# A change to a kernel

A Trainium2 kernel in raw Bass. Each change is traced through the code before it is run; then its result is given, and at the end why.

## The inputs

From the reference program:

~~~python
kernel_name = 'mk_gnn_ffn_d1_gnn_r8_944a0f'
~~~

The reference program's inputs, by name, type and shape:

~~~text
x: float32 [1250, 512]
src: int32 [40000]
dst: int32 [40000]
L0_gnn_W1: float32 [512, 256]
L0_gnn_b1: float32 [256]
L0_gnn_W2: float32 [256, 512]
L0_gnn_b2: float32 [512]
L0_ffn_W_gate: float32 [512, 8]
L0_ffn_b_gate: float32 [8]
L0_ffn_W_thr: float32 [512, 1]
L0_ffn_b_thr: float32 [1]
L0_ffn_W_exp: float32 [8, 512, 512]
L0_ffn_b_exp: float32 [8, 512]
~~~

## The kernel

This version passes the check below. Parts that the changes do not touch are left out, as marked.

~~~python
from contextlib import ExitStack
import concourse.bass as bass
from concourse import mybir
ALU = mybir.AluOpType
ACT = mybir.ActivationFunctionType
AX_X = mybir.AxisListType.X
F32 = mybir.dt.float32
F16 = mybir.dt.float16
I32 = mybir.dt.int32
I16 = mybir.dt.int16
ds = bass.ds
LN_EPS = 1e-5
MAX_THRESHOLD = 0.25
WSCALE = 64.0
def gnn_moe(nc, x, src, dst, W1, b1, W2, b2, Wg, bg, Wt, bt, We, be, out):
    N, D = x.shape
    C = W1.shape[1]
    NE = src.shape[0]
    EXP = We.shape[0]
    TILES = 10
    R = N // TILES
    KD = D // 128
    KC = C // 128
    EP = 125
    GJ = 4
    ROWS = NE // (EP * GJ)
    CH = ROWS * GJ
    WIN = 12
    HI = 10
    LO = 125
    SW = HI * LO
    POS = WIN * HI
    SEG = 126
    SEGS = 2
    HOT = SEGS * SEG
    REC = 2 * SEGS
    SHIFT = 128 - SEG
    NG = 54
    NV = 2 * NG
    CAP = 6
    RINGS = 5
    LAG = 5
    SUM_LAG = 7
    FIXED = ((1, 2, (6, 6)), (2, 1, (4, 4)), (3, 1, (6,)), (4, 1, (5,)), (5, 1, (4,)))
    LOOP = ((1, (5, 5), 0), (2, (4, 4), 0), (3, (6,), 11), (4, (5,), 9), (5, (4,), 7), (10, (6,), 5), (13, (5,), 4),
            (30, (4,), 3), (NG - 1, (3,), 2), (NG, (2,), 0))
    FRONT = max(behind for g, parts, behind in LOOP)
    PADS = max(n * sum(parts) for end, n, parts in FIXED) + 2 * max(sum(parts) + behind for g, parts, behind in LOOP)
    CHUNKS = FRONT + CH + PADS
    WORD = 4096
    ROUND = 12582912.0
    G1 = EXP + 1
    BANK = 512
# ... lines 54 to 57 left out
    with ExitStack() as ctx:
        def sb(name, shape, dt=F32):
            return ctx.enter_context(nc.sbuf_tensor(name, shape, dt))
        def sem(name):
            return ctx.enter_context(nc.semaphore(name))
        ps_g = ctx.enter_context(nc.psum_tensor("ps_g", [128, 5 * BANK], F32))
        ps_w = [ctx.enter_context(nc.psum_tensor(f"ps_w{i}", [128, BANK], F32)) for i in range(2)]
        ps_a = ctx.enter_context(nc.psum_tensor("ps_a", [128, BANK], F32))
        g_view = ps_g[:, 0:KC * SW].rearrange("p (c s) -> p c s", c=KC)
        RING = 4
# ... lines 68 to 71 left out
        YS = len(ps_y)
        ps_first = ps_exp + [ps_w[0][0:R, :], ps_a[0:R, :], ps_w[1][0:R, :]]
        FIRST_AT = (0, 1, 2, 3, 4, 5, 6, 0, 1, 4)
        FILL_AT = TILES - RING
        PAIRS = TILES // 2
        UNITS = PAIRS * (EXP - 1)
        H = D // 2
        ps_y4 = [ps_g[:, 4 * BANK:5 * BANK], ps_g[:, 3 * BANK:4 * BANK], ps_a[:, :], ps_w[1][:, :]]
        ps_x3 = [ps_g[:, 2 * BANK:3 * BANK], ps_g[:, 0:BANK], ps_g[:, BANK:2 * BANK]]
        Y_AFTER = (1, 4, 6, 7)
        X_AFTER = (3, 8, 9)
        ps_spare = ps_w[0]
        BLOCKS = 7
# ... lines 85 to 89 left out
        TABLE = (NV - 4) * POS + SEG
        PIECE = 700
        PIECES = -(-TABLE // PIECE)
        PIECES_AHEAD = 5
# ... lines 94 to 103 left out
        ones = sb("ones", [128, 128])
# ... lines 105 to 139 left out
        HOTS = 8
# ... lines 141 to 147 left out
        XTS = 4
        x_t_all = sb("x_t", [128, 2 * 4 * 2 * 128])
        x_t = [x_t_all[:, i * KD * R:(i + 1) * KD * R].rearrange("p (k t) -> p k t", k=KD) for i in range(XTS)]
        r_all = sb("r_sb", [128, TILES * C])
        r_sb = r_all[0:R, :].rearrange("p (t c) -> p t c", t=TILES)
        counts = [sb(f"counts{i}", [128, 2 * LO]) for i in range(RINGS)]
        late = sb("late", [128, 4 * SW])
        a_t = [late[0:R, i * SW:(i + 1) * SW] for i in range(3)]
        a_sum = late[0:R, 3 * SW:4 * SW]
# ... lines 157 to 161 left out
        g_sb = early[:, :].rearrange("p (c s) -> p c s", c=KC)
        KB = 3 * EXP
# ... lines 164 to 170 left out
        W_GROUPS = ((0, 4), (4, 8), (8, TILES))
# ... lines 172 to 174 left out
        S_SLOTS = 3
# ... lines 176 to 208 left out
        wg_in, bg_in, be_in = sem("wg_in"), sem("bg_in"), sem("be_in")
        we_in = [sem(f"we_in{i}") for i in range(2)]
        const_base, const_ready = sem("const_base"), sem("const_ready")
        places_ready, pads_ready = sem("places_ready"), sem("pads_ready")
        self_base, self_ready = sem("self_base"), sem("self_ready")
        keys_placed = sem("keys_placed")
        prep, keys_ready = sem("prep"), sem("keys_ready")
        keys_turned, hits_ready, hits_turned = sem("keys_turned"), sem("hits_ready"), sem("hits_turned")
        rows_ready, row_step = sem("rows_ready"), sem("row_step")
        ends_ready, wrows_ready, wtab_ready = sem("ends_ready"), sem("wrows_ready"), sem("wtab_ready")
        ln1_mean, ln1_squares, ln1_std, ln1_rstd = sem("ln1_mean"), sem("ln1_squares"), sem("ln1_std"), sem("ln1_rstd")
        w1_mean, w1_ready = sem("w1_mean"), sem("w1_ready")
        r_scaled, b1_ready, b2_done, b2_ready = sem("r_scaled"), sem("b1_ready"), sem("b2_done"), sem("b2_ready")
        x_turned, x_t_ready = sem("x_turned"), sem("x_t_ready")
        r_done, r_ready = sem("r_done"), sem("r_ready")
        hot_ready = [sem(f"hot_ready{p}") for p in range(2)]
        hot_used = sem("hot_used")
        win_done, win_out = sem("win_done"), sem("win_out")
        win_moved = [sem(f"win_moved{q}") for q in range(RINGS)]
        pool_moved = [sem(f"pool_moved{q}") for q in range(RINGS)]
        a_summed = sem("a_summed")
        g_done = sem("g_done")
        we_hi_done, we_lo_done = sem("we_hi_done"), sem("we_lo_done")
        wg_hi_done, wg_lo_done = sem("wg_hi_done"), sem("wg_lo_done")
        deg_done, deg_ready = sem("deg_done"), sem("deg_ready")
        g_out, y_done, xb_ready, x1_ready = sem("g_out"), sem("y_done"), sem("xb_ready"), sem("x1_ready")
        ln2_stats, ln2_mv, ln2_std, ln2_rstd = sem("ln2_stats"), sem("ln2_mv"), sem("ln2_std"), sem("ln2_rstd")
        ln2_shift = sem("ln2_shift")
        xn2_ready, xn2_turned, xhi_ready, xlo_ready = sem("xn2_ready"), sem("xn2_turned"), sem("xhi_ready"), sem("xlo_ready")
        gate_done, gate_step, exps_ready = sem("gate_done"), sem("gate_step"), sem("exps_ready")
        logits_ready = sem("logits_ready")
        weight_ready = sem("weight_ready")
        exp_done, acc_step = sem("exp_done"), sem("acc_step")
        bias_added, out_sent = sem("bias_added"), sem("out_sent")
        xt_ready, s_pads, s_added, s_hi_done, s_lo_done = (sem("xt_ready"), sem("s_pads"), sem("s_added"), sem("s_hi_done"),
                                                           sem("s_lo_done"))
        t_added, wb_hi_done, wb_lo_done = sem("t_added"), sem("wb_hi_done"), sem("wb_lo_done")
        product_done = sem("product_done")
        mask_ready, be_hi_done, be_ready, bias_zeroed = sem("mask_ready"), sem("be_hi_done"), sem("be_ready"), sem("bias_zeroed")
        w_hi_done, w_3_ready, w_turned, w_t_ready, bias_done = (sem("w_hi_done"), sem("w_3_ready"), sem("w_turned"),
                                                                sem("w_t_ready"), sem("bias_done"))
        ln1_warm = sem("ln1_warm")
        CONSTS = 9
        SLOTS = TILES
        SLOT_STEPS = 2
        SLOTTED = 13
        RSTD_AT = {1: 0, 4: 1, 8: 2, 12: 3, 16: 4}
        MOMENTS_AHEAD = 4
        POOL_MOVES = 8
        LATE_PIECES = 14
        turn_bank = [ps_g[:, (3 + k) * BANK:(4 + k) * BANK] for k in range(2)]
        r_bank = [ps_g[0:R, (1 + k) * BANK:(1 + k) * BANK + C] for k in range(2)]
        mean_bank = ps_g[:, 2 * BANK:2 * BANK + C]
        G_PARTS = ((0, 1), (1, 5), (5, TILES))
        SUMS_AT = {9: 0, 10: 1, 11: 2}
        tokens = [slice(i * R, (i + 1) * R) for i in range(TILES)]
        def windows_of(g):
            return (2 * g,) if g in (0, 1, NG - 1) else (2 * g, 2 * g + 1)
        def row_of(v):
            return WIN * (v // 2) if v < 4 else WIN * (v - 2)
        def fixed_of(g):
            n, parts = next(((n, parts) for end, n, parts in FIXED if g < end), (0, ()))
            return n, tuple((s, m) for s in range(len(windows_of(g))) for m in parts)
        def loop_of(g):
            parts = next(parts for end, parts, behind in LOOP if g < end)
            return tuple((s, m) for s in range(len(windows_of(g))) for m in parts)
        def size_of(parts):
            return sum(m for s, m in parts if s == 0)
        def stage_of(g):
            return g + sum(n for end, n, parts in FIXED if end <= g)
        def last_step_of(g):
            return g + sum(n for end, n, parts in FIXED if end <= g + 1)
        def hot_at(stage, p):
            return 2 * (stage % 4) + p
        def group_rows(fill, *rows):
            a = 0
            for end, parts, behind in LOOP:
                n, ahead = sum(parts), fixed_of(a)[0] * size_of(fixed_of(a)[1])
                value_of = {"add_a": (n - 1) / 2.0 - CH - ahead, "add_b": (n - 1) / 2.0 - CH - ahead - behind, "first_b": float(behind),
                            "inv": 1.0 / n, "size": float(n * REC * WORD), "base": float((FRONT + CH + ahead) * REC * (WORD + 1))}
                for row, name in rows:
                    fill(row, value_of[name], a, end)
                a = end
        def behind_of(g):
            return next(behind for end, parts, behind in LOOP if g < end)
        def table_part(g):
            return -(-(row_of(windows_of(g)[-1]) * HI + SEG) // PIECE)
        MOVES, MOVED, MOVED_BY, LAST = [], [], {}, {}
        total, total_pool = [0] * RINGS, [0] * RINGS
        MOVED_POOL, MOVED_POOL_BY = [], {}
# ... lines 299 to 316 left out
        def by_pool(g, s):
            return s == 1 and g >= POOL_MOVES
        def move(eng, g, strip, begun):
            q = g % RINGS
            landed = pool_moved[q] if by_pool(g, strip) else win_moved[q]
            for s, a, z, tile, at in MOVES[g]:
                if s == strip:
                    if tile > begun[0]:
                        begun[0] = tile
                        eng.wait_ge(g_done, tile - 2)
                        eng.wait_ge(a_summed, max(tile - 3, 1))
                    eng.dma_start(a_t[tile % 3][at:at + z - a, :].rearrange("p (h l) -> p h l", h=HI),
                                  counts[q][SHIFT + a * HI:SHIFT + z * HI, s * LO:(s + 1) * LO]).then_inc(landed, 16)
        def moved(eng, tile):
            for q in range(RINGS):
                eng.wait_ge(win_moved[q], MOVED_BY[tile][q])
                if MOVED_POOL_BY[tile][q]:
                    eng.wait_ge(pool_moved[q], MOVED_POOL_BY[tile][q])
        PRODUCT, READ = {}, {}
# ... lines 336 to 342 left out
        def expert_of(u):
            return 1 + u // PAIRS
        block = ctx.enter_context(nc.Block())
        @block.sync
        def _(sp):
# ... lines 348 to 354 left out
            sp.dma_start(b1_all[:, :], b1.partition_broadcast(R)).then_inc(b1_in, 16)
            sp.dma_start(b1_col[:, :], b1.rearrange("(c p) -> p c", p=128), allow_slow_non_contiguous=True).then_inc(b1_in, 16)
            def load_expert(e):
                sp.dma_start(stage[e % 2][:, :].rearrange("p (k f) -> p k f", k=KD),
                             We[e, :, :].rearrange("(k p) f -> p k f", p=128)).then_inc(we_in[e % 2], 16)
# ... lines 360 to 362 left out
            sp.dma_start(wg_sb[:, :, EXP:G1], Wt.rearrange("(k p) c -> p k c", p=128),
                         allow_slow_non_contiguous=True).then_inc(wg_in, 16)
            sp.dma_start(bg_sb[:, 0:EXP], bg.partition_broadcast(R)).then_inc(bg_in, 16)
            sp.dma_start(bg_sb[:, EXP:G1], bt.partition_broadcast(R)).then_inc(bg_in, 16)
# ... lines 367 to 388 left out
        def _(pool):
            nc.gpsimd.memset(ident[:, :], 0.0).then_inc(const_base, 1)
            nc.gpsimd.memset(ones[:, :], 1.0).then_inc(const_ready, 1)
            nc.gpsimd.memset(eps[:, :], LN_EPS).then_inc(const_ready, 1)
            nc.gpsimd.iota(base_row[:, 0:4], pattern=[[WIN, 2], [2 * N, 2]], base=0, channel_multiplier=0,
                           allow_small_or_imprecise_dtypes=True).then_inc(const_ready, 1)
            nc.gpsimd.iota(base_row[:, 4:NV], pattern=[[WIN, NV - 4]], base=2 * WIN, channel_multiplier=0,
                           allow_small_or_imprecise_dtypes=True).then_inc(const_ready, 1)
            nc.gpsimd.iota(last_row[:, 0:4], pattern=[[WIN, 2], [2 * N, 2]], base=WIN - 1, channel_multiplier=0,
                           allow_small_or_imprecise_dtypes=True).then_inc(const_ready, 1)
            nc.gpsimd.iota(last_row[:, 4:NV], pattern=[[WIN, NV - 4]], base=3 * WIN - 1, channel_multiplier=0,
                           allow_small_or_imprecise_dtypes=True).then_inc(const_ready, 1)
            nc.gpsimd.iota(places_all[:, 0:PIECE], pattern=[[1, PIECE]], base=0, channel_multiplier=0,
                           allow_small_or_imprecise_dtypes=True).then_inc(places_ready, 1)
            nc.gpsimd.iota(piece_base[:, :], pattern=[[PIECE, PIECES]], base=0, channel_multiplier=0,
                           allow_small_or_imprecise_dtypes=True).then_inc(places_ready, 1)
            nc.gpsimd.iota(c_up[:, :], pattern=[[1, GJ]], base=1, channel_multiplier=GJ,
                           allow_small_or_imprecise_dtypes=True).then_inc(const_ready, 1)
            nc.gpsimd.iota(c_down[:, :], pattern=[[-1, GJ]], base=CH, channel_multiplier=-GJ,
                           allow_small_or_imprecise_dtypes=True).then_inc(const_ready, 1)
            pool.wait_ge(const_base, 1)
            nc.gpsimd.affine_select(out=ident[:, :], in_=ident[:, :], compare_op=ALU.not_equal, fill=1.0,
# ... lines 411 to 413 left out
            def fill(row, value, a, z):
                nc.gpsimd.memset(row[:, a:z], value).then_inc(rows_ready, 1)
# ... lines 416 to 423 left out
            def block_sums(e):
                w = stage[e % 2][:, :].rearrange("p (k f) -> p k f", k=KD)
                b11, b12, b21, b22 = w[:, 0:2, 0:H], w[:, 0:2, H:D], w[:, 2:4, 0:H], w[:, 2:4, H:D]
                pool.wait_ge(we_in[e % 2], 16 * (e // 2 + 1))
                pool.wait_ge(wb_lo_done, BLOCKS * (e - 1))
                nc.gpsimd.tensor_tensor(t_sum[:, T1 - T1, :, :], b12, b11, ALU.subtract).then_inc(t_added, 1)
                nc.gpsimd.tensor_tensor(t_sum[:, T3 - T1, :, :], b22, b12, ALU.subtract).then_inc(t_added, 1)
                pool.wait_ge(t_added, 4 * (e - 1) + 1)
                nc.gpsimd.tensor_tensor(t_sum[:, T2 - T1, :, :], b22, t_sum[:, T1 - T1, :, :], ALU.subtract).then_inc(t_added, 1)
                pool.wait_ge(t_added, 4 * (e - 1) + 3)
                nc.gpsimd.tensor_tensor(t_sum[:, T4 - T1, :, :], b21, t_sum[:, T2 - T1, :, :], ALU.subtract).then_inc(t_added, 1)
# ... lines 435 to 465 left out
        def _(act):
            def load_rest(k, a, z):
                act.dma_start(x_sb[112:R, a:z, :], x.rearrange("(t p) d -> p t d", p=R)[112:R, a:z, :]).then_inc(x_rest[k], 16)
            act.wait_ge(const_ready, 2)
            nc.scalar.activation(std1[:, 0:1], eps[0:R, :], ACT.Sqrt).then_inc(ln1_warm, 1)
            def moments(i):
                act.wait_ge(x_in[i // 2], 16)
                act.wait_ge(x_rest[min(i // 2, 1)], 16)
                nc.scalar.activation(moment_out[:, :], x_sb[:, i, :], ACT.Copy, scale=-1.0 / D,
                                     accum_out=minus_mean1[:, i:i + 1]).then_inc(ln1_mean, 1)
                act.wait_ge(ln1_mean, i + 1)
                nc.scalar.activation(moment_out[:, :], x_sb[:, i, :], ACT.Square, bias=minus_mean1[:, i:i + 1], scale=1.0,
                                     accum_out=squares1[:, i:i + 1]).then_inc(ln1_squares, 1)
                act.wait_ge(ln1_squares, i + 1)
                nc.scalar.activation(std1[:, i:i + 1], squares1[:, i:i + 1], ACT.Sqrt, bias=eps[0:R, :], scale=1.0 / D).then_inc(ln1_std, 1)
            def turned(i):
                act.wait_ge(x_turned, i + 1)
                if i >= XTS:
                    act.wait_ge(r_done, i - XTS + 1)
                nc.scalar.activation(x_t[i % XTS][:, :, :], turn_bank[i % 2].rearrange("p (k t) -> p k t", k=KD)[:, :, 0:R],
                                     ACT.Copy).then_inc(x_t_ready, 1)
            def rectified(i):
                act.wait_ge(r_done, i + 1)
                act.wait_ge(ln1_rstd, i // 2 + 1)
                nc.scalar.activation(r_sb[:, i, :], r_bank[i % 2], ACT.Copy, scale=rstd1[:, i:i + 1]).then_inc(r_scaled, 1)
            def block_out(g):
                q = g % RINGS
                if g >= RINGS:
                    act.wait_ge(win_moved[q], MOVED[g - RINGS])
                    if MOVED_POOL[g - RINGS]:
                        act.wait_ge(pool_moved[q], MOVED_POOL[g - RINGS])
                act.wait_ge(win_done, g + 1)
                cols = LO * len(windows_of(g))
                nc.scalar.activation(counts[q][:, 0:cols], ps_w[g % 2][:, 0:cols], ACT.Copy).then_inc(win_out, 1)
            def table(k):
                a, z = k * PIECE, min((k + 1) * PIECE, TABLE)
                nc.scalar.activation(places_all[:, a:z], places_all[:, 0:z - a], ACT.Identity, bias=piece_base[:, k:k + 1],
                                     scale=1.0).then_inc(places_ready, 1)
            def bias_sides():
                act.wait_ge(b1_in, 32)
                nc.scalar.activation(b1_all[:, :], b1_all[:, :], ACT.Copy, scale=-1.0).then_inc(b1_ready, 1)
                for c in range(KC):
                    nc.scalar.activation(b1_wide[:, c, :], ones[:, 0:R], ACT.Copy, scale=b1_col[:, c:c + 1]).then_inc(b1_ready, 1)
            load_rest(0, 0, 2)
            load_rest(1, 2, TILES)
# ... lines 511 to 515 left out
            for a in (0, WIN):
                at = LO if a == 0 else 2 * LO + WIN
                nc.scalar.activation(self_lo[0:2 * WIN, at:at + WIN], ident[0:2 * WIN, a:a + WIN], ACT.Copy).then_inc(self_ready, 1)
            key_view = keys[:, FRONT * REC:(FRONT + CH) * REC].rearrange("p (c t) -> p c t", t=REC)
            act.wait_ge(keys_turned, 1)
            nc.scalar.activation(key_view[:, :, 0:2], ps_w[0][0:EP, 0:CH].unsqueeze(2).broadcast_to([EP, CH, 2]),
                                 ACT.Copy).then_inc(keys_placed, 1)
            moments(0)
            act.wait_ge(keys_turned, 2)
            nc.scalar.activation(key_view[:, :, 2:REC], ps_w[1][0:EP, 0:CH].unsqueeze(2).broadcast_to([EP, CH, 2]),
                                 ACT.Copy).then_inc(keys_placed, 1)
            turned(0)
            turned(1)
# ... lines 529 to 548 left out
            def high_blocks(e, n):
                w = stage[e % 2][:, :].rearrange("p (k f) -> p k f", k=KD)
                hi = wb_hi[e % 2]
                if n == 0:
# ... lines 553 to 555 left out
                    if e > 2:
                        act.wait_ge(product_done, PRODUCT["P4", PAIRS * (e - 2) - 1])
                    nc.scalar.activation(hi[:, B11, :, :], w[:, 0:2, 0:H], ACT.Copy, scale=WSCALE).then_inc(wb_hi_done, 1)
                if n == 1:
                    nc.scalar.activation(hi[:, B21:B22 + 1, :, :].rearrange("p q k f -> p k q f"),
                                         w[:, 2:4, :].rearrange("p k (q f) -> p k q f", q=2), ACT.Copy, scale=WSCALE).then_inc(wb_hi_done, 1)
                if n == 2 and e > 1:
                    act.wait_ge(t_added, 4 * e)
                    nc.scalar.activation(hi[:, T1:T4 + 1, :, :], t_sum[:, :, :, :], ACT.Copy, scale=WSCALE).then_inc(wb_hi_done, 1)
                if n >= 2 and e == 1:
                    a = T1 + 2 * (n - 2)
                    act.wait_ge(t_added, 4)
                    nc.scalar.activation(hi[:, a:a + 2, :, :], t_sum[:, a - T1:a - T1 + 2, :, :], ACT.Copy,
                                         scale=WSCALE).then_inc(wb_hi_done, 1)
            pieces_done = 1 + PIECES_AHEAD + MOMENTS_AHEAD
            first_out = 1 + max(g for g in range(SLOTTED) if last_step_of(g) < SLOT_STEPS * SLOTS)
            for g in range(first_out, NG):
                block_out(g)
                if g >= LATE_PIECES and g % 2 == 0 and pieces_done < PIECES:
                    table(pieces_done)
                    pieces_done += 1
                if g in (38, 40, 42, 44):
                    high_blocks(1, (g - 38) // 2)
                if g == 34:
                    act.wait_ge(we_in[0], 16)
                    nc.scalar.activation(we_hi, stage[0][:, :], ACT.Copy, scale=WSCALE).then_inc(we_hi_done, 1)
                if g == 36:
                    act.wait_ge(wg_in, 32)
                    nc.scalar.activation(wg_2[:, :, 0:G1], wg_sb[:, :, :], ACT.Copy, scale=WSCALE).then_inc(wg_hi_done, 1)
            act.wait_ge(g_done, TILES)
            for a, z in G_PARTS:
                nc.scalar.activation(g_sb[:, :, a * R:z * R], g_view[:, :, a * R:z * R], ACT.Copy).then_inc(g_out, 1)
            def deviation(i):
                act.wait_ge(ln2_mv, i + 1)
                nc.scalar.activation(std2[:, i:i + 1], mv2[:, i, 1:2], ACT.Sqrt, bias=eps[0:R, :], scale=1.0).then_inc(ln2_std, 1)
            def norm(i):
                act.wait_ge(ln2_shift, i + 1)
                if i >= 2:
                    act.wait_ge(xn2_turned, i - 1)
                nc.scalar.activation(xn[i % 2][:, :], x_sb[:, i, :], ACT.Identity, bias=shift2[:, i:i + 1],
                                     scale=rstd2[:, i:i + 1]).then_inc(xn2_ready, 1)
            def turn(i):
                act.wait_ge(xn2_turned, i + 1)
                turned_x = ps_t[i % 2][:, :].rearrange("p (k t) -> p k t", k=KD)[:, :, 0:R]
                nc.scalar.activation(xt[:, :, tokens[i]], turned_x, ACT.Copy).then_inc(xt_ready, 1)
                nc.scalar.activation(xhi[:, :, tokens[i]], turned_x, ACT.Copy).then_inc(xhi_ready, 1)
            def high_sums(j):
                act.wait_ge(s_pads, 1 + S_SLOTS)
                act.wait_ge(s_added, 4 * (j + 1))
                nc.scalar.activation(s_hi[:, j, :, :, :], s_sum[j % S_SLOTS], ACT.Copy).then_inc(s_hi_done, 1)
            for i in range(TILES + 2):
                if i >= 2:
# ... lines 608 to 619 left out
            act.wait_ge(weight_ready, 1)
            nc.scalar.activation(w_hi[:, :, :], weight[:, :, :], ACT.Copy).then_inc(w_hi_done, 1)
            act.wait_ge(w_hi_done, 1)
            nc.scalar.activation(w_3[:, :, 0:2 * EXP].rearrange("p t (r e) -> p t r e", r=2),
                                 w_hi[:, :, :].unsqueeze(2).broadcast_to([R, TILES, 2, EXP]), ACT.Copy).then_inc(w_3_ready, 1)
            for n in range(3):
                high_blocks(2, n)
            act.wait_ge(be_in, 48)
            nc.scalar.activation(be_hi, be_in3, ACT.Copy).then_inc(be_hi_done, 1)
            act.wait_ge(bias_zeroed, 2)
            for g, (a, z) in enumerate(W_GROUPS):
                act.wait_ge(w_turned, g + 1)
                nc.scalar.activation(w_t[0:KB, a * R:z * R], ps_spare[0:KB, 0:(z - a) * R], ACT.Copy).then_inc(w_t_ready, 1)
            for e in range(3, EXP):
                for n in range(3):
# ... lines 635 to 640 left out
        def _(dve):
            def fill(row, value, a, z):
                nc.vector.memset(row[:, a:z], value).then_inc(rows_ready, 1)
            nc.vector.memset(row_add[:, 1, :, 0], 0.0).then_inc(rows_ready, 1)
            group_rows(fill, (row_add[:, 0, :, 0], "add_a"), (row_add[:, 0, :, 1], "add_b"), (row_add[:, 1, :, 1], "first_b"))
            dve.wait_ge(dst_in, 16)
            nc.vector.tensor_reduce(cmin[:, :], dst_i[:, :, :], AX_X, ALU.min).then_inc(prep, 1)
            nc.vector.tensor_reduce(cmax[:, :], dst_i[:, :, :], AX_X, ALU.max).then_inc(prep, 1)
            dve.wait_ge(const_ready, CONSTS)
# ... lines 650 to 680 left out
            dve.wait_ge(wrows_ready, 1)
            dve.wait_ge(rows_ready, 1 + 6 * len(LOOP))
            nc.vector.tensor_tensor(row_ends[:, :, :, :], ps_a[0:1, 0:2 * NV].rearrange("p (a g s) -> p a g s", a=2, s=2),
                                    row_add[:, :, :, :], ALU.add).then_inc(row_step, 1)
# ... lines 685 to 694 left out
            dve.wait_ge(row_step, 6)
            nc.vector.tensor_scalar(row_steps[:, :], row_part[:, :], 1.0, None, ALU.max).then_inc(row_step, 1)
            dve.wait_ge(row_step, 7)
            nc.vector.tensor_copy(wtab[:, NG:2 * NG], row_steps[:, :]).then_inc(wtab_ready, 1)
# ... lines 699 to 704 left out
            def rstd(j):
                dve.wait_ge(ln1_std, 2 * j + 2)
                nc.vector.reciprocal(rstd1[:, 2 * j:2 * j + 2], std1[:, 2 * j:2 * j + 2]).then_inc(ln1_rstd, 1)
            def centre():
                dve.wait_ge(w1_mean, 1)
                nc.vector.scalar_tensor_tensor(out=w1_sb[:, :, :], in0=mean_bank.unsqueeze(1).broadcast_to([128, KD, C]),
                                               scalar=-1.0 / D, in1=w1_sb[:, :, :], op0=ALU.mult, op1=ALU.add).then_inc(w1_ready, 1)
            def first_norm(n):
                if n == 0:
                    centre()
                if n in RSTD_AT:
                    rstd(RSTD_AT[n])
            def places_of(v, n):
                base = places_all[0:EP, 0:SEG]
                return bass.AP(base.tensor, base.offset, [list(base.ap[0]), [0, n], [row_of(v) * HI, SEGS], [2, SEG // 2], [1, 2]])
# ... lines 720 to 725 left out
                def one_step(stage, parts, k, ahead):
                    for p, (s, n) in enumerate(parts):
                        key_at = nc.s_assert_within(
                            k + (s * behind_of(g) + sum(m for r, m in parts[:p] if r == s) - ahead) * REC, 0, (CHUNKS - n) * REC,
                            skip_runtime_bounds_check_because="the table's steps begin at or behind a group's first chunk, the pads hold the rest")
                        if p == 0:
                            dve.wait_ge(hot_used, dve.snap(need_reg))
                        nc.vector.tensor_tensor(hot[hot_at(stage, p)][:, 0:n, :].rearrange("p c (k x j) -> p c k x j", k=SEGS, j=2),
                                                places_of(windows[s], n),
                                                keys[:, ds(key_at, n * REC)].rearrange("p (c k j) -> p c k j", k=SEGS, j=2).unsqueeze(3)
                                                .broadcast_to([EP, n, SEGS, SEG // 2, 2]),
                                                ALU.is_equal).then_inc(hot_ready[p], 1)
                def step_done():
                    dve.reg_add(turn_reg, turn_reg, 1)
                    dve.reg_add(need_reg, turn_reg, 1)
# ... lines 741 to 758 left out
            def column_sum(i):
                moved(dve, i)
                if i > 1:
                    dve.wait_ge(a_summed, i - 1)
                nc.vector.tensor_tensor(a_sum, a_t[0] if i == 1 else a_sum, a_t[i % 3], ALU.add).then_inc(a_summed, 1)
            def block_sum(q):
                w = stage[1][:, :].rearrange("p (k f) -> p k f", k=KD)
# ... lines 766 to 777 left out
            def raise_to_bias(half):
                a, z = half * TILES // 2, (half + 1) * TILES // 2
                dve.wait_ge(b1_ready, 1 + KC)
                dve.wait_ge(r_scaled, z)
                nc.vector.tensor_tensor(r_sb[:, a:z, :], r_sb[:, a:z, :], b1_all[:, :].unsqueeze(1).broadcast_to([R, z - a, C]),
                                        ALU.max).then_inc(r_ready, 1)
            RAISE_AT = {11: 0, 17: 1}
            SUM_AT = {5: T1, 6: T3, 7: T2, 8: T4}
            COLUMNS_AT = {LAST[i] + SUM_LAG: i for i in range(1, TILES - 2)}
# ... lines 787 to 802 left out
            def low_block(e, q):
                w = stage[e % 2][:, :].rearrange("p (k f) -> p k f", k=KD)
                of = {B11: w[:, 0:2, 0:H], B21: w[:, 2:4, 0:H], B22: w[:, 2:4, H:D]}
                dve.wait_ge(wb_hi_done, 3 * (e - 1) + (1 if q == B11 else 2 if q <= B22 else 3) + (1 if e > 1 or q >= T1 + 2 else 0))
                nc.vector.scalar_tensor_tensor(out=wb_lo[e % 2][:, q, :, :], in0=of[q] if q <= B22 else t_sum[:, q - T1, :, :],
                                               scalar=WSCALE, in1=wb_hi[e % 2][:, q, :, :],
                                               op0=ALU.mult, op1=ALU.subtract).then_inc(wb_lo_done, 1)
            for q in (B11, B21, B22, T1, T2):
                low_block(1, q)
            column_sum(TILES - 1)
            for q in (T3, T4):
                low_block(1, q)
            nc.vector.tensor_reduce(be_mask[:, :], ident[0:KB, EXP:2 * EXP], AX_X, ALU.add).then_inc(mask_ready, 1)
            dve.wait_ge(b2_in, 16)
            dve.wait_ge(b2_done, 1)
            nc.vector.tensor_tensor(b2_sb[:, :], ps_w[1][0:R, :], b2_sb[:, :], ALU.add).then_inc(b2_ready, 1)
            dve.wait_ge(deg_done, 1)
            nc.vector.tensor_copy(deg1[:, :], ps_a[0:R, 0:TILES]).then_inc(deg_ready, 1)
            dve.wait_ge(deg_ready, 1)
            dve.wait_ge(b2_ready, 1)
            dve.wait_ge(bg_in, 32)
            for i in range(TILES):
                nc.vector.scalar_tensor_tensor(out=x_sb[:, i, :], in0=b2_sb[:, :], scalar=deg1[:, i:i + 1], in1=x_sb[:, i, :],
                                               op0=ALU.mult, op1=ALU.add).then_inc(xb_ready, 1)
            def turn_over(i):
                if i < TILES:
                    dve.wait_ge(xb_ready, i + 1)
                    dve.wait_ge(y_done, i + 1)
                    nc.vector.tensor_tensor(x_sb[:, i, :], ps_y[i % YS], x_sb[:, i, :], ALU.add).then_inc(x1_ready, 1)
                if 1 <= i <= TILES:
                    dve.wait_ge(ln2_std, i)
                    nc.vector.reciprocal(rstd2[:, i - 1:i], std2[:, i - 1:i]).then_inc(ln2_rstd, 1)
                if i < TILES:
                    dve.wait_ge(x1_ready, i + 1)
                    nc.vector.bn_stats(stats2[:, i, :], x_sb[:, i, :]).then_inc(ln2_stats, 1)
                if 1 <= i <= TILES:
                    dve.wait_ge(ln2_rstd, i)
                    nc.vector.scalar_tensor_tensor(out=shift2[:, i - 1:i], in0=mv2[:, i - 1, 0:1], scalar=-1.0, in1=rstd2[:, i - 1:i],
                                                   op0=ALU.mult, op1=ALU.mult).then_inc(ln2_shift, 1)
                if i < TILES:
                    dve.wait_ge(ln2_stats, i + 1)
                    nc.vector.bn_aggr(mv2[:, i, :], stats2[:, i, :]).then_inc(ln2_mv, 1)
                if i >= 2:
                    dve.wait_ge(xhi_ready, i - 1)
                    dve.wait_ge(xt_ready, i - 1)
                    nc.vector.tensor_tensor(xlo[:, :, tokens[i - 2]], xt[:, :, tokens[i - 2]],
                                            xhi[:, :, tokens[i - 2]], ALU.subtract).then_inc(xlo_ready, 1)
            def low_sums(j):
                dve.wait_ge(s_hi_done, j + 1)
                nc.vector.tensor_tensor(s_lo[:, j, :, :, :], s_sum[j % S_SLOTS], s_hi[:, j, :, :, :],
                                        ALU.subtract).then_inc(s_lo_done, 1)
            s = [0]
            def step(ins):
                ins.then_inc(gate_step, 1)
                s[0] = s[0] + 1
                dve.wait_ge(gate_step, s[0])
            def per_tile(col):
                return col[:, :].unsqueeze(2).broadcast_to([R, TILES, EXP])
            def gate_weights():
                dve.wait_ge(gate_done, TILES)
                step(nc.vector.scalar_tensor_tensor(out=lg_b[:, :, :], in0=ps_gate[:, :, G1:2 * G1], scalar=1.0 / WSCALE,
# ... lines 864 to 870 left out
                dve.wait_ge(exps_ready, 2)
                nc.vector.tensor_scalar(te1[:, :], te[:, :], 1.0, None, ALU.add).then_inc(gate_step, 1)
                step(nc.vector.tensor_reduce(ex_sum[:, :], ex[:, :, :], AX_X, ALU.add))
                s[0] = s[0] + 1
# ... lines 875 to 892 left out
            def add_first(i):
                dve.wait_ge(exp_done, i + 1)
                nc.vector.scalar_tensor_tensor(out=x_sb[:, i, :], in0=ps_first[FIRST_AT[i]], scalar=weight_s[:, 0, i:i + 1],
                                               in1=x_sb[:, i, :], op0=ALU.mult, op1=ALU.add).then_inc(acc_step, 1)
            def add_bias(i):
                dve.wait_ge(bias_done, i + 1)
                nc.vector.tensor_tensor(x_sb[:, i, :], ps_spare[0:R, :], x_sb[:, i, :], ALU.add).then_inc(bias_added, 1)
            def add_product(name, u, bank, i, a, z, at):
                dve.wait_ge(product_done, PRODUCT[name, u])
                dve.wait_ge(acc_step, READ[name, u] - 2)
                nc.vector.scalar_tensor_tensor(out=x_sb[:, i, a:z], in0=bank[0:R, at:at + z - a],
                                               scalar=weight_s[:, expert_of(u), i:i + 1], in1=x_sb[:, i, a:z],
                                               op0=ALU.mult, op1=ALU.add).then_inc(acc_step, 1)
# ... lines 906 to 917 left out
            for u in range(UNITS + 1):
# ... lines 919 to 951 left out
                if u == 4:
                    dve.wait_ge(be_hi_done, 1)
                    dve.wait_ge(bias_zeroed, 2)
                    dve.wait_ge(mask_ready, 1)
                    nc.vector.tensor_scalar(be_mask[:, :], be_mask[:, :], -1.0, None, ALU.mult).then_inc(mask_ready, 1)
                    dve.wait_ge(mask_ready, 2)
                    nc.vector.scalar_tensor_tensor(out=be_3[0:KB, :], in0=be_hi, scalar=be_mask[:, :], in1=be_in3,
                                                   op0=ALU.mult, op1=ALU.add).then_inc(be_ready, 1)
        @block.tensor
        def _(pe):
# ... lines 962 to 968 left out
            def turn_keys(a, key, bank):
                pe.wait_ge(keys_ready, a + 1)
                for j in range(GJ):
                    turned = nc.tensor.transpose(bank[0:EP, 0:CH].rearrange("p (g j) -> p j g", j=GJ)[:, j, :], key[:, j, :],
                                                 ident[0:ROWS, 0:ROWS])
                turned.then_inc(keys_turned, 1)
# ... lines 975 to 980 left out
            def turn_x(i):
                if i % 2 == 0:
                    pe.wait_ge(x_in[i // 2], 16)
                if i in (0, 2):
                    pe.wait_ge(x_rest[i // 2], 16)
                if i >= 2:
                    pe.wait_ge(x_t_ready, i - 1)
                for k in range(KD):
                    t = nc.tensor.transpose(turn_bank[i % 2][:, k * 128:k * 128 + R], x_sb[:, i, k * 128:(k + 1) * 128], ident[0:R, 0:R])
                t.then_inc(x_turned, 1)
            pe.sem_inc(hot_used, 1)
            turn_x(0)
            turn_x(1)
            pe.wait_ge(w1_in, 16)
            for k in range(KD):
                mean = nc.tensor.matmul(mean_bank, ones[:, :], w1_sb[:, k, :], start=(k == 0), stop=(k == KD - 1))
            mean.then_inc(w1_mean, 1)
            pe.wait_ge(wtab_ready, 2)
            pe.wait_ge(keys_placed, 2)
            def hidden(i):
                if i == 0:
                    pe.wait_ge(w1_ready, 1)
                if i >= 2:
                    pe.wait_ge(r_scaled, i - 1)
                pe.wait_ge(x_t_ready, i + 1)
                for k in range(KD):
                    z = nc.tensor.matmul(r_bank[i % 2], x_t[i % XTS][:, k, :], w1_sb[:, k, :], start=(k == 0), stop=(k == KD - 1))
                z.then_inc(r_done, 1)
            cuts = [(c, max(c * SW, k * BANK), min((c + 1) * SW, (k + 1) * BANK))
                    for c in range(KC) for k in range(5) if max(c * SW, k * BANK) < min((c + 1) * SW, (k + 1) * BANK)]
            def aggregate(i, first, last, closes=None):
                if first == 0:
                    moved(pe, i)
                    if i == 0:
                        pe.wait_ge(r_scaled, TILES)
                    pe.wait_ge(r_ready, 1 if i < TILES // 2 else 2)
                for n, (c, a, z) in enumerate(cuts[first:last]):
                    opens = i == 0 and (first + n == 0 or a // BANK != cuts[first + n - 1][1] // BANK)
                    g = nc.tensor.matmul(ps_g[:, a:z], r_sb[:, i, c * 128:(c + 1) * 128], a_t[i % 3][:, a - c * SW:z - c * SW],
                                         start=opens, stop=False, skip_group_check=True)
                    if n == 0 and closes is not None:
                        g.then_inc(win_done, 1)
                if last == len(cuts):
                    g.then_inc(g_done, 1)
            turn_reg = pe.alloc_register("pe_turn")
            pe.reg_mov(turn_reg, 1)
            def slot_behind(step):
                k = step // SLOT_STEPS
                if k * SLOT_STEPS == step and k < SLOTS:
                    if k == 0:
                        turn_x(2)
                        turn_x(3)
                    hidden(k)
                    if k + XTS < TILES:
                        turn_x(k + XTS)
            def self_entries(g):
                bank = ps_w[g % 2]
                cols = LO * len(windows_of(g))
                row = row_of(2 * g)
                tile, at = row // R, row % R
                last = min(row + WIN * len(windows_of(g)), N)
                whole = last <= (tile + 1) * R
                rows = 128 if whole else (tile + 1) * R - row
                nc.tensor.matmul(bank[:, 0:cols], self_pos[0:rows, HI - 1 - tile:HI - 1 - tile + 128],
                                 self_lo[0:rows, LO - at:LO - at + cols], start=True, stop=False, skip_group_check=True)
                if not whole:
                    a = 0 if rows <= WIN else LO
                    nc.tensor.matmul(bank[:, a:cols], self_pos[:, HI - 2 - tile:HI - 2 - tile + 128],
                                     self_lo[:, 2 * LO - at + a:2 * LO - at + cols], start=False, stop=False, skip_group_check=True)
            def count(g):
                bank = ps_w[g % 2]
# ... lines 1052 to 1054 left out
                def one_step(stage, parts):
                    turn = pe.snap(turn_reg)
                    for p, (s, n) in enumerate(parts):
                        one_hots = hot[hot_at(stage, p)]
                        pe.wait_ge(hot_ready[p], turn)
                        for c in range(n):
                            mm = nc.tensor.matmul(bank[:, s * LO:(s + 1) * LO], one_hots[:, c, HOT - 128:HOT], one_hots[:, c, 0:LO],
                                                  start=False, stop=False, skip_group_check=True)
                    mm.then_inc(hot_used, 1)
                    pe.reg_add(turn_reg, turn_reg, 1)
# ... lines 1065 to 1074 left out
            for i in range(TILES - 1):
                for n in range(len(cuts)):
                    g = LAST[i] + LAG + min(n, 4)
                    if i == 0:
                        g = SLOTTED + n // 2
                    if i == 1:
                        g = max(g, SLOTTED + 3)
                    pieces.setdefault(g, []).append((i, n))
            assert last_step_of(SLOTTED - 1) >= SLOT_STEPS * (SLOTS - 1)
            for g in range(NG):
                count(g)
                if g not in pieces:
                    nc.tensor.matmul(ps_w[g % 2][:, 0:2], zeros[0:1, 0:128], zeros[0:1, 0:2], start=False, stop=True,
                                     skip_group_check=True).then_inc(win_done, 1)
                    slot_behind(last_step_of(g))
                else:
                    i, n = pieces[g][0]
                    aggregate(i, n, n + len(pieces[g]), closes=g)
            for g in sorted(pieces):
                if g >= NG:
                    aggregate(TILES - 2, pieces[g][0][1], pieces[g][-1][1] + 1)
            aggregate(TILES - 1, 0, 2)
            pe.wait_ge(w2_in, 16)
            pe.wait_ge(b1_ready, 1 + KC)
            pe.wait_ge(win_out, NG)
            for c in range(KC):
                b = nc.tensor.matmul(ps_w[1][0:R, :], b1_wide[:, c, :], w2_sb[:, c, :], start=(c == 0), stop=(c == KC - 1))
            b.then_inc(b2_done, 1)
            pe.wait_ge(a_summed, TILES - 1)
            for i in range(TILES):
                dg = nc.tensor.matmul(ps_a[0:R, i:i + 1], a_sum[:, i * R:(i + 1) * R], ones[0:R, 0:1], start=True, stop=True)
            dg.then_inc(deg_done, 1)
            aggregate(TILES - 1, 2, len(cuts))
            def y_tile(i):
                pe.wait_ge(g_out, 1 + sum(i >= z for a, z in G_PARTS))
                if i >= YS:
                    pe.wait_ge(x1_ready, i - YS + 1)
                elif i >= 1:
                    pe.wait_ge(g_out, len(G_PARTS))
                for c in range(KC):
                    y = nc.tensor.matmul(ps_y[i % YS], g_sb[:, c, tokens[i]], w2_sb[:, c, :], start=(c == 0), stop=(c == KC - 1))
                y.then_inc(y_done, 1)
            def turn(i):
                pe.wait_ge(xn2_ready, i + 1)
                if i == 1:
                    pe.wait_ge(b2_ready, 1)
                if i > 1:
                    pe.wait_ge(xhi_ready, i - 1)
                if i == 0:
                    pe.wait_ge(deg_ready, 1)
                for k in range(KD):
                    t = nc.tensor.transpose(ps_t[i % 2][:, k * 128:k * 128 + R], xn[i % 2][:, k * 128:(k + 1) * 128], ident[0:R, 0:R])
                t.then_inc(xn2_turned, 1)
            def gate(i):
                pe.wait_ge(xlo_ready, i + 1)
                if i == 0:
                    pe.wait_ge(wg_lo_done, 1)
                    pe.wait_ge(g_out, len(G_PARTS))
                for k in range(KD):
                    nc.tensor.matmul(ps_gate[:, i, :], xhi[:, k, tokens[i]], wg_2[:, k, :], start=(k == 0), stop=False,
                                     skip_group_check=True)
                for k in range(KD):
                    gt = nc.tensor.matmul(ps_gate[:, i, 0:G1], xlo[:, k, tokens[i]], wg_2[:, k, 0:G1], start=False,
                                          stop=(k == KD - 1), skip_group_check=True)
                gt.then_inc(gate_done, 1)
            def first_expert(i):
                bank = ps_first[FIRST_AT[i]]
                if FIRST_AT[i] in FIRST_AT[:i]:
                    pe.wait_ge(acc_step, 1 + FIRST_AT.index(FIRST_AT[i]))
                elif i < RING:
                    pe.wait_ge(x1_ready, YS + 2 + i)
                elif i == RING:
                    pe.wait_ge(x1_ready, YS + 1)
                else:
                    pe.wait_ge(xhi_ready, TILES - 2 + i - RING)
                for k in range(KD):
                    hi_w = we_hi[:, k * D:(k + 1) * D]
                    lo_w = we_lo[:, k * D:(k + 1) * D]
                    nc.tensor.matmul(bank, xhi[:, k, tokens[i]], hi_w, start=(k == 0), stop=False)
                    nc.tensor.matmul(bank, xhi[:, k, tokens[i]], lo_w, start=False, stop=False)
                    mm = nc.tensor.matmul(bank, xlo[:, k, tokens[i]], hi_w, start=False, stop=(k == KD - 1))
                mm.then_inc(exp_done, 1)
            for i in range(4):
# ... lines 1158 to 1171 left out
            def tile_of(i, k):
                at = k * N + i * R
                return split[:, at:at + 128], split[:, KD * N + at:KD * N + at + 128]
            def sum_of(j, c, k):
                return s_hi[:, j, c, k, :], s_lo[:, j, c, k, :]
            def product(u, halves, q, out_cols, opens):
                par = expert_of(u) % 2
                for k, (hi_x, lo_x) in enumerate(halves):
                    nc.tensor.matmul(out_cols, hi_x, wb_hi[par][:, q, k, :], start=(opens and k == 0), stop=False, skip_group_check=True)
                    nc.tensor.matmul(out_cols, hi_x, wb_lo[par][:, q, k, :], start=False, stop=False, skip_group_check=True)
                    mm = nc.tensor.matmul(out_cols, lo_x, wb_hi[par][:, q, k, :], start=False, stop=(k == 1), skip_group_check=True)
                mm.then_inc(product_done, 1)
            def turn_weights(g):
                a, z = W_GROUPS[g]
                if g == 0:
                    pe.wait_ge(w_3_ready, 2)
                    pe.wait_ge(acc_step, TILES)
                else:
                    pe.wait_ge(w_t_ready, g)
                for i in range(a, z):
                    t = nc.tensor.transpose(ps_spare[0:KB, (i - a) * R:(i - a + 1) * R], w_3[:, i, :], ident[0:R, 0:R])
                t.then_inc(w_turned, 1)
            def bias_tile(i):
                if i == 0:
                    pe.wait_ge(w_t_ready, len(W_GROUPS))
                    pe.wait_ge(be_ready, 1)
                else:
                    pe.wait_ge(bias_added, i)
                nc.tensor.matmul(ps_spare[0:R, :], w_t[:, tokens[i]], be_3[:, :], start=True, stop=True).then_inc(bias_done, 1)
            for u in range(UNITS + 1):
                e, j = expert_of(u), u % PAIRS
# ... lines 1203 to 1239 left out
_INS = ['x', 'src', 'dst', 'L0_gnn_W1', 'L0_gnn_b1', 'L0_gnn_W2', 'L0_gnn_b2', 'L0_ffn_W_gate', 'L0_ffn_b_gate',
        'L0_ffn_W_thr', 'L0_ffn_b_thr', 'L0_ffn_W_exp', 'L0_ffn_b_exp']
_OUTS = [((1250, 512), 'float32')]
def kernel(**inputs):
# ... lines 1244 to 1249 left out
    for name in _INS:
        a = _np.ascontiguousarray(inputs[name])
        arrays[f"in_{name}_dram"] = a
        args.append(nc.dram_tensor(f"in_{name}_dram", a.shape, _mybir.dt.from_np(a.dtype), kind="ExternalInput").ap())
    for i, (shape, dtype) in enumerate(_OUTS):
        dt = _mybir.dt.from_np(_np.dtype(dtype))
        args.append(nc.dram_tensor(f"out_{i}_dram", shape, dt, kind="ExternalOutput").ap())
# ... lines 1257 to 1261 left out
~~~

## The check

Each version is built for the chip and then run in the instruction-level simulator with its race detector on. The run must end, and the outputs must be finite and agree with the reference within bounds. A version can fail by a data race, a semaphore race, a deadlock, NaN or inf, wrong values, a read of memory that it has not written, or a refusal by the build. The simulator fills memory that was never written with NaN and refuses most reads of bytes that still belong to an earlier tile.

## Change 1, to the kernel above

~~~diff
--- before.py
+++ after.py
@@ -224,6 +224,7 @@
         hot_ready = [sem(f"hot_ready{p}") for p in range(2)]
         hot_used = sem("hot_used")
         win_done, win_out = sem("win_done"), sem("win_out")
+        g_begun = sem("g_begun")
         win_moved = [sem(f"win_moved{q}") for q in range(RINGS)]
         pool_moved = [sem(f"pool_moved{q}") for q in range(RINGS)]
         a_summed = sem("a_summed")
@@ -250,6 +251,7 @@
         ln1_warm = sem("ln1_warm")
         CONSTS = 9
         SLOTS = TILES
+        BIAS_AHEAD = 3
         SLOT_STEPS = 2
         SLOTTED = 13
         RSTD_AT = {1: 0, 4: 1, 8: 2, 12: 3, 16: 4}
@@ -582,8 +584,11 @@
                 if g == 36:
                     act.wait_ge(wg_in, 32)
                     nc.scalar.activation(wg_2[:, :, 0:G1], wg_sb[:, :, :], ACT.Copy, scale=WSCALE).then_inc(wg_hi_done, 1)
+            act.wait_ge(g_begun, 1)
+            for c in range(KC):
+                nc.scalar.activation(g_sb[:, c, 0:R], g_view[:, c, 0:R], ACT.Copy).then_inc(g_out, 1)
             act.wait_ge(g_done, TILES)
-            for a, z in G_PARTS:
+            for a, z in G_PARTS[1:]:
                 nc.scalar.activation(g_sb[:, :, a * R:z * R], g_view[:, :, a * R:z * R], ACT.Copy).then_inc(g_out, 1)
             def deviation(i):
                 act.wait_ge(ln2_mv, i + 1)
@@ -821,9 +826,11 @@
             dve.wait_ge(deg_ready, 1)
             dve.wait_ge(b2_ready, 1)
             dve.wait_ge(bg_in, 32)
-            for i in range(TILES):
+            def add_bias(i):
                 nc.vector.scalar_tensor_tensor(out=x_sb[:, i, :], in0=b2_sb[:, :], scalar=deg1[:, i:i + 1], in1=x_sb[:, i, :],
                                                op0=ALU.mult, op1=ALU.add).then_inc(xb_ready, 1)
+            for i in range(BIAS_AHEAD):
+                add_bias(i)
             def turn_over(i):
                 if i < TILES:
                     dve.wait_ge(xb_ready, i + 1)
@@ -842,6 +849,8 @@
                 if i < TILES:
                     dve.wait_ge(ln2_stats, i + 1)
                     nc.vector.bn_aggr(mv2[:, i, :], stats2[:, i, :]).then_inc(ln2_mv, 1)
+                if i + BIAS_AHEAD < TILES:
+                    add_bias(i + BIAS_AHEAD)
                 if i >= 2:
                     dve.wait_ge(xhi_ready, i - 1)
                     dve.wait_ge(xt_ready, i - 1)
@@ -1008,17 +1017,20 @@
                 z.then_inc(r_done, 1)
             cuts = [(c, max(c * SW, k * BANK), min((c + 1) * SW, (k + 1) * BANK))
                     for c in range(KC) for k in range(5) if max(c * SW, k * BANK) < min((c + 1) * SW, (k + 1) * BANK)]
+            def cut(i, n):
+                c, a, z = cuts[n]
+                opens = i == 0 and (n == 0 or a // BANK != cuts[n - 1][1] // BANK)
+                return nc.tensor.matmul(ps_g[:, a:z], r_sb[:, i, c * 128:(c + 1) * 128], a_t[i % 3][:, a - c * SW:z - c * SW],
+                                        start=opens, stop=False, skip_group_check=True)
             def aggregate(i, first, last, closes=None):
                 if first == 0:
                     moved(pe, i)
                     if i == 0:
                         pe.wait_ge(r_scaled, TILES)
                     pe.wait_ge(r_ready, 1 if i < TILES // 2 else 2)
-                for n, (c, a, z) in enumerate(cuts[first:last]):
-                    opens = i == 0 and (first + n == 0 or a // BANK != cuts[first + n - 1][1] // BANK)
-                    g = nc.tensor.matmul(ps_g[:, a:z], r_sb[:, i, c * 128:(c + 1) * 128], a_t[i % 3][:, a - c * SW:z - c * SW],
-                                         start=opens, stop=False, skip_group_check=True)
-                    if n == 0 and closes is not None:
+                for n in range(first, last):
+                    g = cut(i, n)
+                    if n == first and closes is not None:
                         g.then_inc(win_done, 1)
                 if last == len(cuts):
                     g.then_inc(g_done, 1)
@@ -1093,7 +1105,11 @@
             for g in sorted(pieces):
                 if g >= NG:
                     aggregate(TILES - 2, pieces[g][0][1], pieces[g][-1][1] + 1)
-            aggregate(TILES - 1, 0, 2)
+            moved(pe, TILES - 1)
+            begin = (0, 2, 3)
+            for n in begin:
+                g = cut(TILES - 1, n)
+            g.then_inc(g_begun, 1)
             pe.wait_ge(w2_in, 16)
             pe.wait_ge(b1_ready, 1 + KC)
             pe.wait_ge(win_out, NG)
@@ -1101,16 +1117,19 @@
                 b = nc.tensor.matmul(ps_w[1][0:R, :], b1_wide[:, c, :], w2_sb[:, c, :], start=(c == 0), stop=(c == KC - 1))
             b.then_inc(b2_done, 1)
             pe.wait_ge(a_summed, TILES - 1)
-            for i in range(TILES):
-                dg = nc.tensor.matmul(ps_a[0:R, i:i + 1], a_sum[:, i * R:(i + 1) * R], ones[0:R, 0:1], start=True, stop=True)
-            dg.then_inc(deg_done, 1)
-            aggregate(TILES - 1, 2, len(cuts))
+            for k, n in enumerate(n for n in range(len(cuts)) if n not in begin):
+                g = cut(TILES - 1, n)
+                for i in range(5 * k, min(5 * k + 5, TILES)):
+                    dg = nc.tensor.matmul(ps_a[0:R, i:i + 1], a_sum[:, i * R:(i + 1) * R], ones[0:R, 0:1], start=True, stop=True)
+                    if i == TILES - 1:
+                        dg.then_inc(deg_done, 1)
+            g.then_inc(g_done, 1)
             def y_tile(i):
-                pe.wait_ge(g_out, 1 + sum(i >= z for a, z in G_PARTS))
+                pe.wait_ge(g_out, KC + sum(i >= z for a, z in G_PARTS))
                 if i >= YS:
                     pe.wait_ge(x1_ready, i - YS + 1)
                 elif i >= 1:
-                    pe.wait_ge(g_out, len(G_PARTS))
+                    pe.wait_ge(g_out, KC + len(G_PARTS) - 1)
                 for c in range(KC):
                     y = nc.tensor.matmul(ps_y[i % YS], g_sb[:, c, tokens[i]], w2_sb[:, c, :], start=(c == 0), stop=(c == KC - 1))
                 y.then_inc(y_done, 1)
@@ -1129,7 +1148,7 @@
                 pe.wait_ge(xlo_ready, i + 1)
                 if i == 0:
                     pe.wait_ge(wg_lo_done, 1)
-                    pe.wait_ge(g_out, len(G_PARTS))
+                    pe.wait_ge(g_out, KC + len(G_PARTS) - 1)
                 for k in range(KD):
                     nc.tensor.matmul(ps_gate[:, i, :], xhi[:, k, tokens[i]], wg_2[:, k, :], start=(k == 0), stop=False,
                                      skip_group_check=True)
~~~

### Trace

1. The hunks, in order.
- `g_begun`: a new semaphore.
- `BIAS_AHEAD = 3`: a constant.
- Scalar engine: G part (0,1) becomes KC copies from `g_view[:, c, 0:R]` into `g_sb[:, c, 0:R]`, behind `g_begun`. The other parts stay behind `g_done`.
- Vector engine: the `x_sb` bias loop becomes `add_bias(i)`. Three are issued up front and the rest inside `turn_over`. Touches `x_sb`, `xb_ready`.
- Tensor engine: `cut(i, n)` is split out of `aggregate`. Tile 9 runs cuts 0, 2, 3 first, then the rest interleaved with the degree matmuls. Touches `ps_g`, `ps_a`, `g_begun`, `deg_done`, `g_done`.
- `y_tile` and `gate`: new `g_out` thresholds.

2. Shapes. N is 1250, R is 125, SW is 1250, D is 512. `ps_g` has 2560 columns and `g_view` is its first KC*SW, so KC is at most 2. `r_bank` and the PSUM layout fit KC = 2. Cuts by (c, a, z):
- n0 (0, 0, 512), bank 0
- n1 (0, 512, 1024), bank 1
- n2 (0, 1024, 1250), bank 2
- n3 (1, 1250, 1536), bank 2
- n4 (1, 1536, 2048), bank 3
- n5 (1, 2048, 2500), bank 4

3. Does `cut` keep the old `opens`? For i = 0: n0 opens, n1 opens (bank 1 against 0), n2 opens, n3 does not (1250//512 = 2, 1024//512 = 2), n4 and n5 open. That equals the old expression with first+n. For i = 9 nothing opens, so order between banks does not alter the sum. In `aggregate`, `n == first` is the old `n == 0`, so `win_done` is still raised on the first matmul of a piece.

4. Are the columns read early final? Copy c = 0 reads columns 0..125, bank 0, written last by n0. Copy c = 1 reads 1250..1375, bank 2, written last by n3. `begin = (0, 2, 3)` issues all three writers of banks 0 and 2, and `g.then_inc(g_begun, 1)` sits on n3. The Trainium skill says matmuls complete in program order and that an increment on the matmul itself fires on completion. `act.wait_ge(g_begun, 1)` therefore covers all of tile 9 in both banks, and tiles 0..8 before it.

5. Can a bank collide? While the Scalar engine reads banks 0 and 2, the Tensor engine writes `ps_w[1]` (b2), `ps_a` (degrees) and banks 1, 3, 4 through n1, n4, n5. The Trainium skill states that different banks do not collide. Then `act.wait_ge(g_done, TILES)` precedes the reads of (1,5) and (5,10): columns 125..1250 and 1375..2500, all banks. `y_tile(0)` could write `ps_y[0]` during those reads; that was equally allowed before by `g_out >= 1`, with the same parts pending, and its new wait of 2 is no weaker: both old and new sit after the last cut on the queue and before the later copies. `ps_y` itself is in left-out lines.

6. The tail of tile 9. Remaining n: 1, 4, 5.
- k = 0: cut 1, degrees 0..4
- k = 1: cut 4, degrees 5..9; `deg_done` is raised at i = 9
- k = 2: cut 5, `range(10, 10)` is empty

After the loop `g` is cut 5, so `g_done` reaches 10 on the last matmul. All six cuts run once: {0,2,3} and {1,4,5}. The generator variable `n` is its own scope; `begin` and `cuts` are locals of the block function.

7. Waits lost with `aggregate(TILES - 1, 0, 2)`. `moved(pe, TILES - 1)` is restated. The `r_ready` wait of 2 is dropped, but tile 5's `aggregate` has waited for `r_ready` 2 on the same queue. The `a_t[0]` refill waits for `g_done` 7 and `a_summed` 6, unchanged. The degree matmuls still follow `pe.wait_ge(a_summed, TILES - 1)`.

8. Can the new order wait in a ring? The Scalar engine stops at `g_begun` after its last `block_out`. The Tensor engine reaches n3 after `moved(pe, 9)`, which needs the window copies already issued by then. `a_summed` 9 needs `column_sum(9)`, behind `low_block` for T2, whose high blocks were issued at g = 38..44. None needs `g_out`. No ring there.

9. `g_out` values. Increments: KC = 2, then 2 more, total 4. `y_tile(0)`: 2 + 0 = 2, both copies of tile 0. `y_tile(1)`: 2 + 1 = 3, and for i below YS also 2 + 3 - 1 = 4. `y_tile(4)`: 3, part (1,5) done. `y_tile(5)` and `y_tile(9)`: 4. `gate(0)`: 4. All match the total.

10. Does `g_sb` now overwrite live bytes? It is a view of `early`, whose other users are in left-out lines. After `g_begun`, the window counts are over, since `moved` for tile 9 follows them. The Tensor reads newly unordered with this write are `b1_wide`, `w2_sb`, `a_sum`, `ones`. `a_sum` is in `late` and `ones` has its own allocation. No printed line puts `b1_wide` or `w2_sb` in `early`; nothing further is shown.

11. `add_bias` counts. Up front: `xb_ready` 3. `turn_over(0)` waits 1 and issues tile 3; `turn_over(3)` waits 4, already issued by `turn_over(0)`; `turn_over(6)` issues tile 9; `turn_over(9)` waits 10. Each `x_sb[:, i, :]` is biased before `ps_y` is added, ordered by `dve.wait_ge(xb_ready, i + 1)`. `deg1`, `b2_sb` and `bg_in` waits stand ahead of the first three.

12. Name clash? The Vector block later has another `def add_bias(i)` beginning `dve.wait_ge(bias_done, i + 1)`, in the same function. `turn_over` looks the name up when it is called. If it were first called after that second definition, `turn_over(0)` would wait for `bias_done` 4, and `xb_ready` would stay at 3: a hang. If its loop stands before it, the right function runs. The call loop is not printed: it can be among the lines left out after `gate_weights` begins, ahead of `add_first`, or among those after `add_product`. `turn_over` and `gate_weights` are the stage before `add_first`, and every name they need is defined by then, so the earlier place is consistent with the printed text. The printed lines do not establish a hang, but this remains the main risk.

13. Operand legality. The new copies are `ACT.Copy` of 128 partitions by 125 fp32, PSUM to SBUF, one bank each; starts 0 and 1250 are element aligned. One more semaphore is added; the printed ones stay under the 256 the Trainium skill gives.

14. Weighing. The riskiest new access is the early read of banks 0 and 2, closed by `g.then_inc(g_begun, 1)` on cut 3. The `g_out` and `xb_ready` counts agree. The one open point is the rebound name `add_bias`, which hangs only if the unseen `turn_over` loop follows the second definition. The forecast is that the version passes, with a hang as the alternative.

Verdict before the run: it passes the check (chance of passing: 62 in 100).

### Result

The version deadlocked.

~~~text
DeadlockException: Deadlock detected!
simulate(): machine quiescent with 26 timeline(s) still parked — deadlock:
  core 0 I-206: parked on SemWait { wait: SyncWait { sync_type: semaphore, id: 174, ant_name: Some("y_done"), wait_mode: sem_ge_imm, wait_value: Some(10), wait_reg: None }, receive_overhead_ns: 0 }
  core 0 I-3247: parked on SemWait { wait: SyncWait { sync_type: semaphore, id: 212, ant_name: Some("bias_done"), wait_mode: sem_ge_imm, wait_value: Some(4), wait_reg: None }, receive_overhead_ns: 7 }
  core 0 I-411: parked on SemWait { wait: SyncWait { sync_type: semaphore, id: 195, ant_name: Some("xt_ready"), wait_mode: sem_ge_imm, wait_value: Some(2), wait_reg: None }, receive_overhead_ns: 35 }
[cut]
~~~

## Trying a fix

Step 12 of the trace found this fault: the message has I-3247 parked on `bias_done` for 4, which is `dve.wait_ge(bias_done, i + 1)` with i = 3, reached from `turn_over(0)` through the rebound name `add_bias`. The change's helper needs a name of its own at its definition and both calls.

~~~diff
--- before.py
+++ after.py
@@ -827,9 +827,9 @@
             dve.wait_ge(b2_ready, 1)
             dve.wait_ge(bg_in, 32)
-            def add_bias(i):
+            def add_b2(i):
                 nc.vector.scalar_tensor_tensor(out=x_sb[:, i, :], in0=b2_sb[:, :], scalar=deg1[:, i:i + 1], in1=x_sb[:, i, :],
                                                op0=ALU.mult, op1=ALU.add).then_inc(xb_ready, 1)
             for i in range(BIAS_AHEAD):
-                add_bias(i)
+                add_b2(i)
             def turn_over(i):
                 if i < TILES:
@@ -851,5 +851,5 @@
                     nc.vector.bn_aggr(mv2[:, i, :], stats2[:, i, :]).then_inc(ln2_mv, 1)
                 if i + BIAS_AHEAD < TILES:
-                    add_bias(i + BIAS_AHEAD)
+                    add_b2(i + BIAS_AHEAD)
                 if i >= 2:
                     dve.wait_ge(xhi_ready, i - 1)
~~~

With its own name, `turn_over(0)` issues the `b2_sb` addition for tile 3 and no longer waits for `bias_done`, so `xb_ready` climbs to 10 as `turn_over` proceeds. The patch adds no count and no space. What could remain is a fault the deadlock hid: the early copies into `g_sb`, which shares `early` with users in left-out lines, or a semaphore order around `g_out`. Both look less likely than a pass. Chance of passing: 84 in 100.

The patched version passed the check.

The run confirms the rename: every `xb_ready` increment is now issued and the deadlock is gone; the patched version was not run on a chip. The patch cures the fault, adds no wait and gives up no part of the change. No other printed function name of the change is bound twice in its block. The early copies into `g_sb` were tested only together with the rest of the change.

## Why change 1 failed

The rule is Python's scoping, seen in the code: a closure looks a name up when it is called. Before the change the `b2_sb` additions stood in a plain loop, so no name was shared. The wait cannot end, since `bias_tile` follows `turn_weights`, which waits for `acc_step` 10 from `add_first`, behind `turn_over` on the Vector queue. The emitted program contains this circle, so a chip would hang too (not run).

The trace in hindsight. Step 12 found the clash, then let it go with "the earlier place is consistent with the printed text". That the `turn_over` loop precedes the second definition was assumed from the order of stages. The printed order of definitions leans the other way: `turn_over`, `low_sums`, `step`, `per_tile`, `gate_weights`, `add_first`, `add_bias`, `add_product` are printed in that order with no printed call of `turn_over` between them (lines 864 to 870 and 875 to 892 are left out), and the printed `for u in range(UNITS + 1):` follows them, the shape of a block that defines its helpers first and drives them afterwards. The call loop itself is not printed, so this made a hang the likelier reading, not a certainty; the run settled it.

Step 11 is false for the failing version: it counts `turn_over(0)` as issuing the bias of tile 3 and `turn_over(6)` that of tile 9, before the name was resolved. With the later binding `xb_ready` stops at 3. Step 14 carried the same error into "The `g_out` and `xb_ready` counts agree". In the patched version the counts of step 11 hold.

Step 10's list of newly unordered Tensor reads is short: cuts 1, 4 and 5 also read `r_sb` and `a_t[0]` after `g_begun`. This did no harm, since those lie in `r_all` and `late`.

To carry over. When a change turns a loop body into a nested function, search the whole enclosing function for any other binding of that name, be it a `def`, an assignment or a loop variable. If a closure calls it, the binding at the time of the call decides which instructions and waits are emitted.
